# A change to a kernel

A Trainium2 kernel in raw Bass. Each change is traced through the code before it is run; then its result is given, and at the end why.

## The inputs

From the reference program:

~~~python
kernel_name = 'mk_prb_d2_jaxref_r4_6b225a'
~~~

The reference program's inputs, by name, type and shape:

~~~text
L0_attn_x: float32 [2, 2048, 256]
L0_attn_c_attn_w: float32 [256, 768]
L0_attn_c_attn_b: float32 [768]
L0_attn_c_proj_w: float32 [256, 256]
L0_attn_c_proj_b: float32 [256]
L0_ffn_ln_g: float32 [256]
L0_ffn_ln_b: float32 [256]
L0_ffn_abel_w: float32 [256, 256]
L0_ffn_abel_b: float32 [256]
L0_ffn_gate_w_moe: float32 [256, 8]
L0_ffn_gate_b_moe: float32 [8]
L0_ffn_w1: float32 [8, 256, 1024]
L0_ffn_b1: float32 [8, 1024]
L0_ffn_w2: float32 [8, 1024, 256]
L0_ffn_b2: float32 [8, 256]
L0_ffn_gens: float32 [3, 256, 256]
L0_ffn_mix_w: float32 [512, 1]
L0_ffn_mix_b: float32 [1]
L1_attn_in_proj_w: float32 [1024, 256]
L1_attn_conv_w: float32 [512, 1, 4]
L1_attn_conv_b: float32 [512]
L1_attn_x_proj_w: float32 [48, 512]
L1_attn_dt_proj_w: float32 [512, 16]
L1_attn_dt_proj_b: float32 [512]
L1_attn_A_log: float32 [512, 16]
L1_attn_D: float32 [512]
L1_attn_out_proj_w: float32 [256, 512]
L1_ffn_weight: float32 [256, 256]
L1_ffn_alpha: float32 [1]
L1_ffn_bias: float32 [256]
~~~

## The kernel

This version passes the check below. Parts that the changes do not touch are left out, as marked.

~~~python
import math
from contextlib import ExitStack
import concourse.bass as bass
from concourse import mybir
F32 = mybir.dt.float32
BF16 = mybir.dt.bfloat16
I32 = mybir.dt.int32
ALU = mybir.AluOpType
ACT = mybir.ActivationFunctionType
AX = mybir.AxisListType
ds = bass.ds
P = 128
B, S, D = 2, 2048, 256
T = B * S
NT = T // P
KD = D // P
H, HS = 16, 16
# ... lines 18 to 22 left out
CH = 512
TPC = CH // P
NC = T // CH
CPB = S // CH
QT = S // P
HG = 4
NG = B * H // HG
GPB = NG // B
GR = HG * HS
AG = D + E
QPART = (0, 0, 1, 0, 2, 1)
KPART = (0, 1, 0, 2, 0, 1)
ROWS = len(QPART) * HS
FULL = ROWS + 3
MASKED = -1e30
# ... lines 38 to 55 left out
DEEP = 3
class Chain:
    def __init__(self, eng, sem):
        self.eng, self.sem, self.base, self.turn, self.n = eng, sem, 0, 0, 0
    def enter(self, turn):
        self.base, self.n, self.turn = self.base + self.n, 0, turn
    def leave(self, turns, per):
        assert self.n == per, (self.n, per)
        self.base, self.turn, self.n = self.base + turns * per, 0, 0
    def mark(self, ins):
        ins.then_inc(self.sem, 1)
        self.n += 1
        return self.base + self.turn + self.n
    def link(self, ins):
        self.eng.wait_ge(self.sem, self.mark(ins))
# ... lines 71 to 74 left out
MRING = 4
def max_units():
    out = []
    for qc in range(CPB):
        units = [("max", h, t, k0, min(CH, P * (t + 1) - k0)) for h in range(HG)
                 for t in range(TPC * qc, TPC * (qc + 1)) for k0 in range(0, P * (t + 1), CH)]
# ... lines 81 to 84 left out
EU = [(h, qc, kt, max(0, kt * P - qc * CH))
      for qc in range(CPB) for kt in range(TPC * (qc + 1)) for h in range(HG)]
MU = max_units()
NM, NE = len(MU), len(EU)
STEPS = NE // HG
# ... lines 90 to 93 left out
LAST_STEP = [max(n // HG for n in range(NE) if EU[n][1] == qc) for qc in range(CPB)]
def period_plan(with_exp, with_max):
    out, m, late = [], 0, []
    for n in range(NE if with_exp else 0):
        out.append(("score", n))
        if n % HG == HG - 1 and n > HG:
            step = n // HG - 1
# ... lines 101 to 119 left out
KEYS_STEP = max(n // HG for n in range(NE) if EU[n][2] < QT // 2)
# ... lines 121 to 125 left out
def job_table():
# ... lines 127 to 137 left out
    number, bank, before, last = {}, {}, {}, {}
    for i, (job, b) in enumerate(out):
        number[job], bank[job], before[job] = i, b, last.get(b, -1) + 1
        last[b] = i
    return number, bank, before
JOB, BANK, BEFORE = job_table()
HRING, ARING, AHEAD, XRING, BEHIND = 4, 6, 3, 3, 2
LOGEXP = "natural_log_exp_and_others"
TURN = 6 * math.log(2.0)
def build(nc, x, aw, ab, pw, pb, ln_g, ln_b, abel_w, abel_b, gate_w, gate_b, experts, b2, gens, gens_t,
          mix_w, mix_b, in_wt, conv_w, conv_b, xp_wt, dt_wt, dt_b, a_log, dd, out_wt, tern_wt, alpha, tern_b, out):
    with ExitStack() as ctx:
        ctx.enter_context(nc.allow_non_contiguous_dma(reason="vectors of a few hundred elements"))
        def sb(name, shape, dt=F32, at=ctx):
            return at.enter_context(nc.sbuf_tensor(name, shape, dt))
        def sem(name):
            return ctx.enter_context(nc.semaphore(name))
        def dram(name, shape, dt=F32):
            return nc.dram_tensor(name, shape, dt, kind="Internal").ap()
        def row(t):
            return t.rearrange("(a n) -> a n", a=1)
        def cols(t):
            return t.rearrange("(k p) -> p k", p=P)
        def rows(t):
            return t.rearrange("(t p) d -> p t d", p=P)
        def fat(t):
            return t.rearrange("(k p) n -> p k n", p=P)
        qk_d = dram("qk_parts", [3, 2, NG * GR, S], BF16)
        v_d = dram("v_rows", [T, D])
        xr_d = dram("residual_rows", [T, D])
        ab_d = dram("abel_rows", [T, D])
        at_d = dram("attn_rows", [T, D])
        max_d = dram("max_rows", [CPB, 3, HG * CH], BF16)
        x1_d = dram("x1_rows", [T, D])
        x2_d = dram("x2_rows", [T, D])
        xs_d = dram("expert_in", [NBLK * BR, D])
        ys_d = dram("expert_out", [NBLK * BR, YW])
        x1T_d = dram("x1_columns", [P, KD, T])
        dt_d = dram("step_rows", [2, KI, 2, 4, 8, 2, CH])
        ps = ctx.enter_context(nc.psum_tensor("ps", [P, 8, 512], F32))
        idf = sb("idf", [P, P])
        inw = sb("inw", [P, KD, 2 * INNER])
        cw = sb("cw", [P, KI, TAPS])
        cb = sb("cb", [P, KI])
        xpw = sb("xpw", [P, KI, NX])
        dtw = sb("dtw", [2 * NS + RANK, INNER])
        dtb = sb("dtb", [P, KI])
        A = sb("A", [P, KI, NS])
        Dv = sb("Dv", [P, KI])
        outw = sb("outw", [P, KI, D])
        m0 = ExitStack()
        idb = sb("idb", [P, P], BF16, at=m0)
        mask_q = sb("mask_q", [P, P], BF16, at=m0)
        ones_s = sb("ones_s", [P, P], at=m0)
        lng = sb("lng", [P, 2, KD], at=m0)
        slot = sb("slot", [P, NT, TOPK], I32, at=m0)
        wt = sb("wt", [P, TOPK, NT], at=m0)
        eid = sb("eid", [P, NBLK], at=m0)
        eidi = sb("eidi", [P, NBLK], I32, at=m0)
        adot = sb("adot", [P, NT], at=m0)
        rwb = sb("rwb", [P, D], at=m0)
        rot = sb("rot", [P, KD, D], at=m0)
        tbb = sb("tbb", [P, 1, D], at=m0)
        alph = sb("alph", [P, 1], at=m0)
        tw = sb("tw", [P, KD, D], at=m0)
        mixb = sb("mixb", [P, 1], at=m0)
        mixw = sb("mixw", [P, 2, D], at=m0)
        wpj = sb("wpj", [P, KD, D], at=m0)
        m1 = ExitStack()
        ga = sb("ga", [P, NROT, KD, D], at=m1)
        gt = sb("gt", [P, NROT, KD, D], at=m1)
        gb = sb("gb", [P, NROT, KD, D], at=m1)
        er = sb("er", [P, NROT, KD, D], at=m1)
        et = sb("et", [P, NROT, KD, D], at=m1)
        kid = sb("kid", [P, TAYLOR, KD, D], BF16, at=m1)
        nrm = sb("nrm", [P, 8], at=m1)
        nri = sb("nri", [P, 8], I32, at=m1)
        X1 = sb("X1", [P, NT // 2, D], at=m1)
        XN1 = sb("XN1", [P, NT // 2, D], at=m1)
        XN0 = sb("XN0", [P, NT // 2, D], at=m1)
        X0 = sb("X0", [P, NT // 2, D], at=m1)
        st = sb("st", [P, NT, 6], at=m1)
        sm = sb("sm", [P, 12, NT], at=m1)
        wqkv = sb("wqkv", [P, KD, 3 * D], at=m1)
        bqk = sb("bqk", [P, 4], at=m1)
        bvb = sb("bvb", [P, 1, D], at=m1)
        bpj = sb("bpj", [P, 1, D], at=m1)
        wag = sb("wag", [P, KD, AG], at=m1)
        bag = sb("bag", [96, 2, AG], at=m1)
        bag3 = sb("bag3", [96, AG], BF16, at=m1)
        ones_b = sb("ones_b", [96, P], BF16, at=m1)
        x2h = sb("x2h", [P, TPC, D], at=m1)
        xTc = sb("xTc", [P, KD, CH], at=m1)
        x2c = sb("x2c", [P, KD, CH], at=m1)
        qf = sb("qf", [P, 2, CH], at=m1)
        qr = sb("qr", [P, CH], at=m1)
        q3 = sb("q3", [P, 4, 3, CH], BF16, at=m1)
        Vc = sb("Vc", [P, TPC, D], at=m1)
        ABc = sb("ABc", [P, TPC, D], at=m1)
        lgt = sb("lgt", [P, NT, E], at=m1)
        X, XN = (X0, X1), (XN0, XN1)
        abm = et[:, 0:2, :, :].rearrange("p g k n -> p (g k) n")
        rwp, rwd, rwc = gt[:, 0, :, :], gt[:, 1, :, 0:P], gt[:, 2, 0, 0:KD]
        top = sb("top", [P, 6, NT, E], at=m1)
        tri = sb("tri", [P, P], at=m1)
        onet = sb("onet", [P, NT], at=m1)
        run = sb("run", [P, E, NT], at=m1)
        blk = sb("blk", [P, NBLK], at=m1)
        blki = sb("blki", [P, NBLK], I32, at=m1)
        ex = sb("ex", [P, 6, E], at=m1)
        exi = sb("exi", [P, 2, E], I32, at=m1)
        sl = sb("sl", [P, TOPK, NT], at=m1)
        m1.close()
        mw = ExitStack()
        we = sb("we", [P, WRING, EW], at=mw)
        b2b = sb("b2b", [P, WRING, D], at=mw)
        xg = sb("xg", [P, 2, TB, D], at=mw)
        m2 = ExitStack()
        x2g = sb("x2g", [P, TPC, D], at=m2)
        sidx = sb("sidx", [P, TPC, TOPK], I32, at=m2)
        oT = sb("oT", [P, CH], at=m2)
        ao = sb("ao", [P, TPC, GR], at=m2)
        rec = sb("rec", [P, TPC, HG], at=m2)
        mp = sb("mp", [P, CPB, HG, TPC, CPB], at=m2)
# ... lines 262 to 267 stand in the diff
        qk1 = sb("qk1", [P, 2, HG, S], BF16, at=m2)
        vg = sb("vg", [P, 2, QT, HG, 32], at=m2)
        vl = sb("vl", [P, QT, GR], at=m2)
        Pt = sb("Pt", [P, PRING, CH], at=m2)
        qs, ks = [[t[:, w, :, :] for t in (qk0, qk1)] for w in range(2)]
        m2.close()
        m4 = ExitStack()
        sb("gap4", [P, 2048], at=m4)
        xgT = sb("xgT", [P, KD, BR], at=m4)
        hT = sb("hT", [P, KF, BR], at=m4)
        yb = sb("yb", [P, 2, TB, YW], at=m4)
        yp = sb("yp", [P, D], at=m4)
        m4.close()
        w1 = we[:, :, 0:KD * DF].rearrange("p w (k f) -> p w k f", k=KD)
        w2 = we[:, :, KD * DF:KD * DF + KF * D].rearrange("p w (k n) -> p w k n", k=KF)
        b1 = we[:, :, EW - KF:EW]
        mw.close()
        m3 = ExitStack()
        yg = sb("yg", [P, DEEP, TPC, TOPK, YW], at=m3)
        inx = sb("inx", [P, DEEP, 3, TPC, D], at=m3)
        atT = sb("atT", [P, KD, CH], at=m3)
        mot = sb("mot", [P, 2, TPC, D], at=m3)
        moT = sb("moT", [P, KD, CH], at=m3)
        gz = sb("gz", [P, 2, TOPK, TPC], at=m3)
        ge = sb("ge", [P, 2, TPC], at=m3)
        gw = sb("gw", [P, 2, TOPK, TPC], at=m3)
        gm = sb("gm", [P, 2, TPC], at=m3)
        x1c = sb("x1c", [P, TPC, D], at=m3)
        x1s = sb("x1s", [P, TPC, 6], at=m3)
        x1v = sb("x1v", [P, TPC, 2], at=m3)
        x1e = sb("x1e", [P, TPC], at=m3)
        x1l = sb("x1l", [P, TPC], at=m3)
        x1r = sb("x1r", [P, TPC], at=m3)
        x1q = sb("x1q", [P, TPC], at=m3)
# ... lines 302 to 307 left out
        m0.close()
# ... lines 309 to 334 left out
        c_dve, c_act, c_pool, s_const = sem("c_dve"), sem("c_act"), sem("c_pool"), sem("s_const")
# ... lines 336 to 347 left out
        s_top, s_tex = sem("s_top"), sem("s_tex")
# ... lines 349 to 351 left out
        s_full, s_free = sem("s_full"), sem("s_free")
# ... lines 353 to 372 left out
        dtr_base = [16 * 2 * len(QPART) * NG // 2] * 4 + [16 * NG] * 2
# ... lines 374 to 383 left out
        def _(sp):
# ... lines 385 to 408 left out
            def load_stack(g, par, w, part):
                half = slice(part * (S // 2), (part + 1) * (S // 2))
                for c in range(len(QPART)):
                    src = qk_d[(QPART, KPART)[w][c], w, ds(g * GR, GR), half].rearrange("(h d) t -> d h t", h=HG)
                    sp.dma_start((qs, ks)[w][par][c * HS:(c + 1) * HS, :, half], src).then_inc(s_qk[par][part], 16)
# ... lines 414 to 423 left out
            def store_projected(b, c, n):
# ... lines 425 to 434 left out
                sp.dma_start(rows(xr_d)[:, ds(n * TPC, TPC), :], X[b][:, ds(c * TPC, TPC), :]).then_inc(s_xrd, 16)
            with sp.Fori(0, CPB) as c:
# ... lines 437 to 455 left out
            def store_max(g, par, qc):
# ... lines 457 to 459 left out
                sp.dma_start(qs[par][ROWS:FULL, :, qc * CH:(qc + 1) * CH],
                             max_d[qc].rearrange("a (h n) -> a h n", h=HG)).then_inc(s_mrow[qc], 16)
# ... lines 462 to 466 left out
            def period(g, par, plan, base, more, stack):
# ... lines 468 to 472 left out
                for r, u in enumerate(steps):
# ... lines 474 to 476 left out
                    if not more and r == len(steps) - 1:
                        sp.wait_ge(s_sent, NG + 1)
# ... lines 479 to 482 left out
                    if u[0] == "back":
                        sp.wait_ge(s_free, base + (r + 1))
# ... lines 485 to 514 left out
            with sp.Fori(0, NG // 2 - 1) as i:
# ... lines 516 to 518 left out
            period(NG - 2, 0, FULL_PLAN, NM + (NG - 2) * NR, True, False)
            period(NG - 1, 1, LAST_PLAN, NM + (NG - 1) * NR, False, False)
# ... lines 521 to 534 left out
            sp.wait_ge(s_aod, 16 * (NG * CPB + 1))
# ... lines 536 to 616 left out
        def _(pool):
# ... lines 618 to 621 left out
            po.mark(pool.memset(idb[:, :], 0.0))
            po.mark(pool.memset(mask_q[:, :], 0.0))
# ... lines 624 to 626 left out
            for m in (idf, idb):
                pool.affine_select(out=m[:, :], in_=m[:, :], compare_op=ALU.not_equal, fill=1.0, base=0,
                                   pattern=[[-1, P]], channel_multiplier=1).then_inc(s_const, 1)
            pool.affine_select(out=mask_q[:, :], in_=mask_q[:, :], compare_op=ALU.is_ge, fill=MASKED, base=0,
# ... lines 631 to 642 left out
            for n in range(NC):
                own = slice(n % CPB * TPC, (n % CPB + 1) * TPC)
                xr = X[n // CPB][:, own, :]
                pool.wait_ge(s_x2h, n + 1)
                po.link(pool.tensor_tensor(xr, xr, XN[n // CPB][:, own, :], ALU.add))
# ... lines 648 to 654 left out
            for par in range(2):
                pool.memset(ks[par][ROWS:FULL, :, :], 1.0).then_inc(s_stack, 1)
# ... lines 657 to 659 left out
            def spread(g, par):
                pool.wait_ge(s_vl, (g + 1) * 16)
                alone(pool)
                pool.tensor_copy(vg[:, par, :, :, 0:HS], vl[:, :, :].rearrange("p t (h d) -> p t h d", h=HG)).then_inc(s_vg, 1)
            def scatter(c):
                pool.wait_ge(s_x2g, c * 16 + 16)
                alone(pool)
                po.link(pool.tensor_copy(sidx[:, :, :], slot[:, ds(c * TPC, TPC), :]))
# ... lines 668 to 686 left out
            with pool.Fori(0, NG // 2 - 1) as i:
                po.enter(i * 2)
# ... lines 689 to 695 left out
                po.leave(NG // 2 - 1, 2)
            triangles(NG - 2, range(CPB - 1))
            pool.wait_ge(s_pv, (NG - 2) * STEPS + 2)
            spread(NG - 1, 1)
            scatter(NG - 2)
            triangles(NG - 2, (CPB - 1,))
            triangles(NG - 1, range(CPB - 1))
            scatter(NG - 1)
            triangles(NG - 1, (CPB - 1,))
            stage_end(pool, 2)
            stage_end(pool, 3)
            def gather(c):
                for t in range(TPC):
                    for k in range(TOPK):
                        i = c * TPC + t
                        pool.indirect_dma_start(yg[:, c % DEEP, t, k, :], None, ys_d[:, :],
                                                bass.IndirectOffsetOnAxis(ap=slot[:, i, k:k + 1], axis=0)).then_inc(s_yg[c % DEEP], 16)
# ... lines 713 to 805 left out
        def _(act):
            ac = Chain(act, c_act)
            def deviation(h, k):
                own = slice(h * (NT // 2), (h + 1) * (NT // 2))
                act.wait_ge(s_var, 3 * h + k + 1)
                act.activation(sm[:, 6 * k + 3, own], sm[:, 6 * k + 2, own], ACT.Sqrt).then_inc(s_std, 1)
# ... lines 812 to 816 left out
            def abel_gate(n):
                act.wait_ge(s_abm, n + 1)
                for t in range(TPC):
                    i = n * TPC + t
                    ins = act.activation(abm[:, t, :], abm[:, t, :], ACT.Copy, accum_out=adot[:, i:i + 1])
                ins.then_inc(s_adot, 1)
            def first_norm(n):
                act.wait_ge(s_var, 3 * (n // CPB) + 2)
                for t in range(TPC):
                    i = n * TPC + t
                    j = i % (NT // 2)
                    ins = act.activation(XN[n // CPB][:, j, :], X[n // CPB][:, j, :], ACT.Identity, bias=sm[:, 5, i:i + 1], scale=sm[:, 4, i:i + 1])
                ins.then_inc(s_xn, 1)
            def second_norm(n):
# ... lines 831 to 834 left out
                for t in range(TPC):
                    i = n * TPC + t
                    ins = act.activation(x2h[:, t, :], XN[n // CPB][:, i % (NT // 2), :], ACT.Copy, scale=sm[:, 10, i:i + 1])
                ins.then_inc(s_x2h, 1)
            first_norm(0)
            second_norm(0)
            for n in range(NC):
# ... lines 842 to 862 left out
                if n == 2:
                    act.wait_ge(s_nrm, 3)
                    act.activation(gb[:, :, :, :], gt[:, :, :, :], ACT.Copy, scale=nrm[:, 1:2]).then_inc(s_scaled, 1)
                    act.activation(er[:, :, :, :], ga[:, :, :, :], ACT.Copy, scale=nrm[:, 1:2]).then_inc(s_scaled, 1)
            abel_gate(NC - 1)
            def horner(k):
                for g in range(NROT):
                    act.wait_ge(s_hor, (TAYLOR - k) * NROT + g + 1)
                    act.activation(er[:, g, :, :], ps[:, 4 + g, :].rearrange("p (k n) -> p k n", k=KD), ACT.Copy,
                                   scale=1.0 / k).then_inc(s_hev, 1)
# ... lines 873 to 882 left out
                act.activation(et[:, g, :, :], ps[:, 4 + g, :].rearrange("p (k n) -> p k n", k=KD), ACT.Copy).then_inc(s_mie, 1)
            def squared(i, g):
                act.wait_ge(s_sqp, i * NROT + (g + 1))
                act.activation(er[:, g, :, :], ps[:, 4 + g, :].rearrange("p (k n) -> p k n", k=KD), ACT.Copy).then_inc(s_sqe, 1)
            def turned_and_squared(i):
                for g in range(NROT):
                    turned(i, g)
                for g in range(NROT):
                    squared(i, g)
            for i in range(TWICE):
                turned_and_squared(i)
            more = act.value_load(nri[0:1, 1:2], min_val=1, max_val=200)
            with act.Fori(0, more) as i:
                turned_and_squared(i + TWICE)
            turned(more + TWICE, 0)
            act.wait_ge(s_fin, 1)
            act.activation(gb[:, 0, :, :], ps[:, 6, :].rearrange("p (k n) -> p k n", k=KD), ACT.Copy).then_inc(s_fev, 1)
            act.wait_ge(s_fin, 2)
            act.activation(rot[:, :, :], ps[:, 7, :].rearrange("p (k n) -> p k n", k=KD), ACT.Copy).then_inc(s_fev, 1)
            act.wait_ge(s_rw, KD + 1)
            act.activation(rwb[:, :], ps[:, 5, 0:D], ACT.Copy).then_inc(s_rw, 1)
            act.sem_inc(s_exp, NE)
            act.sem_inc(s_oT, 1)
            def evict(g, qc, base, plan):
                act.wait_ge(s_pv, g * STEPS + (LAST_STEP[qc] + 1 + 2))
                before = [r for r, u in enumerate(ring_of(plan)) if u == ("back", qc - 1)]
                act.wait_ge(s_full, base + (before[0] + 1 if before else 0))
                act.activation(oT[:, :], ps[:, 7, :], ACT.Copy).then_inc(s_oT, 1)
            def exps(g, base, plan):
                for n, (h, qc, kt, q0) in enumerate(EU):
                    if n % HG == 0:
                        act.wait_ge(s_pv, g * STEPS + (n // HG + 1))
                    act.wait_ge(s_score, g * NE + (n + 1))
                    act.activation(Pt[:, n % PRING, q0:CH], ps[:, 4 + n % SRING, q0:CH], ACT.Exp, scale=SCALE).then_inc(s_exp, 1)
                    if n % HG == HG - 1 and n // HG - 1 in LAST_STEP:
                        evict(g, EU[n - HG][1], base, plan)
                evict(g, CPB - 1, base, plan)
            with act.Fori(0, NG - 1) as g:
                exps(g, g * NR + NM, FULL_PLAN)
            exps(NG - 1, NM + (NG - 1) * NR, LAST_PLAN)
            stage_end(act, 2)
            def columns(i, k):
                act.wait_ge(s_tp, 2 * i + k + 1)
                act.activation(xgT[:, k, :], ps[:, 5 + k, 0:BR], ACT.Identity,
                               bias=lng[:, 1, k:k + 1], scale=lng[:, 0, k:k + 1]).then_inc(s_xgT, 1)
            def gelu(i, f):
                act.wait_ge(s_hid, i * KF + f + 1)
                act.activation(hT[:, f, :], ps[:, (i * KF + f) % 3, 0:BR], ACT.Gelu, bias=b1[:, i % WRING, f:f + 1]).then_inc(s_gelu, 1)
            for k in range(KD):
                columns(0, k)
            for i in range(NBLK):
                for f in range(KF):
                    gelu(i, f)
                if i + 1 < NBLK:
                    for k in range(KD):
                        columns(i + 1, k)
            stage_end(act, 3)
            act.wait_ge(s_tw, 4 * 16)
            for k in range(KD):
                act.activation(tq[:, k, :], tw[:, k, :], ACT.Abs, accum_out=tsum[:, k:k + 1]).then_inc(s_abs, 1)
            act.preload_act_table_set(LOGEXP)
            def gate_exp(c):
                act.wait_ge(s_gz, c + 1)
                act.activation(ge[:, c % 2, :], gz[:, c % 2, 0, :], ACT.Exp, scale=-1.0).then_inc(s_ge, 1)
            def weighted(c):
                act.wait_ge(s_gw, c + 1)
                if c > 1:
                    act.wait_ge(s_mop, c - 1)
                for t in range(TPC):
                    ins = act.activation(mot[:, c % 2, t, :], yg[:, c % DEEP, t, 0, 0:D], ACT.Copy, scale=gw[:, c % 2, 0, t:t + 1])
                ins.then_inc(s_mo0, 1)
                act.wait_ge(s_ci[c % DEEP], c // DEEP * 48 + 48)
                for t in range(TPC):
                    ab = inx[:, c % DEEP, 1, t, :]
                    ins = act.activation(ab, ab, ACT.Copy, scale=gm[:, c % 2, t:t + 1])
                ins.then_inc(s_abg, 1)
# ... lines 959 to 971 left out
            def deviation_1(c):
                act.wait_ge(s_x1e, c + 1)
                ac.link(act.activation(x1l[:, :], x1e[:, :], ACT.Ln))
                act.activation(x1r[:, :], x1l[:, :], ACT.Exp, scale=-0.5).then_inc(s_x1r, 1)
# ... lines 976 to 997 left out
            ac.link(act.activation(fix[:, 5:6], fix[:, 7:8], ACT.Copy, scale=-1.0))
# ... lines 999 to 1027 left out
            def below_above(m, d):
                t, l = te[:, d, :], tl[:, d, :]
                ac.mark(act.activation(l, t, ACT.Relu, bias=fix[:, 0:1], scale=-1.0))
# ... lines 1031 to 1034 left out
                ac.mark(act.activation(t, t, ACT.Exp, bias=fix[:, 1:2], scale=-1.0))
                ac.settle()
            def logarithm(m, d):
# ... lines 1038 to 1041 left out
                ac.mark(act.activation(q, t, ACT.Square, bias=fix[:, 2:3], scale=1.0 / math.sqrt(3.0)))
# ... lines 1043 to 1064 left out
            def decay(k):
# ... lines 1066 to 1069 left out
                for a in range(2):
                    g = 4 * (2 * hf + a) + i
                    ins = act.activation(dA[:, k % ARING, a, :], dA[:, k % ARING, a, :], ACT.Exp, scale=A[:, d, g:g + 1])
                ins.then_inc(s_dA, 1)
# ... lines 1074 to 1140 left out
        def _(dve):
# ... lines 1142 to 1144 left out
            def moments(h):
                own, v = slice(h * (NT // 2), (h + 1) * (NT // 2)), half_rows(h)
                dve.wait_ge(s_x[h], 16)
                for i in range(NT // 2):
                    dv.mark(dve.bn_stats(st[:, h * (NT // 2) + i, :], X[h][:, i, :]))
                dv.settle()
                dv.link(dve.tensor_tensor(v[0], st[:, own, 1], st[:, own, 4], ALU.add))
                dv.link(dve.tensor_tensor(v[1], st[:, own, 1], st[:, own, 4], ALU.subtract))
                dv.link(dve.tensor_tensor(v[4], v[1], v[1], ALU.mult))
                dv.link(dve.tensor_tensor(v[5], st[:, own, 2], st[:, own, 5], ALU.add))
# ... lines 1155 to 1183 left out
            def norm_scale():
                dve.wait_ge(s_nrm, 2)
                dv.link(dve.tensor_reduce(nrm[:, 0:1], ps[:, 4:6, 0:512], AX.XY, ALU.max))
# ... lines 1187 to 1233 left out
            dve.tensor_reduce(sm[:, 1, :], tmp, AX.X, ALU.add).then_inc(s_top, 1)
# ... lines 1235 to 1240 left out
            dve.wait_ge(s_cnt, 2)
            before = ps[:, 0, 0:NT * E].rearrange("p (t e) -> p t e", e=E)
            total = ps[:, 1, 0:NT * E].rearrange("p (t e) -> p t e", e=E)
            dve.wait_ge(s_pos, 1)
            for e in range(E):
                dv.mark(dve.tensor_tensor_scan(run[:, e, :], onet[:, :], total[:, :, e], 0.0, ALU.mult, ALU.add))
            dv.settle()
            dv.link(dve.tensor_scalar(exi[:, 0, :], run[:, :, NT - 1], float(BR - 1), None, ALU.add))
            dv.link(dve.tensor_single_scalar(exi[:, 1, :], exi[:, 0, :], BR.bit_length() - 1, ALU.logical_shift_right))
            dv.link(dve.tensor_copy(ex[:, 0, :], exi[:, 1, :]))
            dv.link(dve.tensor_tensor_scan(ex[:, 1, :], onet[:, 0:E], ex[:, 0, :], 0.0, ALU.mult, ALU.add))
            dv.link(dve.tensor_tensor(ex[:, 2, :], ex[:, 1, :], ex[:, 0, :], ALU.subtract))
            dv.link(dve.tensor_scalar(ex[:, 3, :], ex[:, 2, :], float(BR), None, ALU.mult))
            dv.link(dve.tensor_tensor(place, before, run[:, :, :].rearrange("p e t -> p t e"), ALU.add))
            dv.link(dve.tensor_tensor(place, place, total, ALU.subtract))
            dv.link(dve.tensor_tensor(place, place, ex[:, 3:4, :].broadcast_to([P, NT, E]), ALU.add))
            for k, sk in enumerate((s0, s1)):
                dv.link(dve.tensor_tensor(tmp, sk, place, ALU.mult))
                dv.link(dve.tensor_reduce(sl[:, k, :], tmp, AX.X, ALU.add))
                dv.link(dve.tensor_copy(slot[:, :, k], sl[:, k, :]))
                dv.link(dve.tensor_copy(wt[:, k, :], sm[:, 4 + k, :]))
            dv.mark(dve.tensor_copy(blk[:, :], blki[:, :]))
            dv.link(dve.memset(eid[:, :], 0.0))
            for e in range(E):
                dv.link(dve.scalar_tensor_tensor(out=eid[:, :], in0=blk[:, :], scalar=ex[:, 1, e:e + 1], in1=eid[:, :],
                                                 op0=ALU.is_ge, op1=ALU.add))
            dv.link(dve.tensor_scalar(eid[:, :], eid[:, :], float(E - 1), None, ALU.min))
            dv.link(dve.tensor_copy(eidi[:, :], eid[:, :]))
            stage_end(dve, 1)
            def ring(gm, gx, base, plan):
                for r, u in enumerate(ring_of(plan)):
                    slot = ps[:, r % MRING, :]
                    dve.wait_ge(s_full, base + (r + 1))
# ... lines 1274 to 1280 stand in the diff
                                              ALU.max, negate=True).then_inc(s_mn, 1)
                            dve.wait_ge(s_mn, gm * CPB + (qc + 1))
                    elif u[0] == "turn":
                        qc = u[1]
                        if plan is not FIRST_PLAN:
                            dve.wait_ge(s_mrow[qc], gm * 16)
                        v = slot[0:HG * TPC, 0:P]
                        dv.link(dve.tensor_copy(n3[:, qc, 0, :], v))
                        dve.tensor_tensor(nr[:, :], v, n3[:, qc, 0, :], ALU.subtract).then_inc(s_free, 1)
                        dve.wait_ge(s_free, base + (r + 1))
                        dv.link(dve.tensor_copy(n3[:, qc, 1, :], nr[:, :]))
                        dve.tensor_tensor(n3[:, qc, 2, :], nr[:, :], n3[:, qc, 1, :], ALU.subtract).then_inc(s_mr, 1)
                        dve.wait_ge(s_mr, gm * CPB + (qc + 1))
                    else:
                        qc = u[1]
                        v = slot[:, 0:CH].rearrange("p (t h c) -> p t h c", t=TPC, h=HG)
                        dv.link(dve.reciprocal(rec[:, :, :], v[:, :, :, HS]))
                        dve.wait_ge(s_aod, gx * (16 * CPB) + (qc + 1) * 16)
                        o = ao[:, :, :].rearrange("p t (h d) -> p t h d", h=HG)
                        r4 = rec[:, :, :].rearrange("p t (h a) -> p t h a", a=1).broadcast_to([P, TPC, HG, HS])
                        dve.tensor_tensor(o, v[:, :, :, 0:HS], r4, ALU.mult).then_inc(s_free, 1)
                        dve.wait_ge(s_free, base + (r + 1))
            ring(0, None, 0, FIRST_PLAN)
            dve.wait_ge(s_fev, 2)
            dv.link(dve.tensor_tensor(rwp, rot[:, :, :], mixw[:, 1:2, :].broadcast_to([P, KD, D]), ALU.mult))
            dv.link(dve.tensor_reduce(rwc, rwp, AX.X, ALU.add))
            for k in range(KD):
                dve.tensor_scalar(rwd[:, k, :], idf[:, :], rwc[:, k:k + 1], None, ALU.mult).then_inc(s_rw, 1)
            dv.straight()
            with dve.Fori(0, NG - 1) as g:
                dv.enter(g * 12)
                ring(g + 1, g, g * NR + NM, FULL_PLAN)
                dv.leave(NG - 1, 12)
            ring(None, NG - 1, NM + (NG - 1) * NR, LAST_PLAN)
            stage_end(dve, 2)
            def result(i, t):
                par, n = i % 2, TB * i + t
                y = yb[:, par, t, 0:D]
                dve.wait_ge(s_dn, n + 1)
                if i > 1:
                    dve.wait_ge(s_ys[par], 16 * (i // 2))
                dve.tensor_tensor(y, ps[:, 3 + t, 0:D], b2b[:, i % WRING, :], ALU.add).then_inc(s_yr, 1)
                dve.wait_ge(s_yr, n + 1)
                dv.link(dve.tensor_tensor(yp[:, :], y, rwb[:, :], ALU.mult))
                dve.tensor_reduce(yb[:, par, t, D:YW], yp[:, :], AX.X, ALU.add).then_inc(s_yb, 1)
            dv.straight()
            for i in range(NBLK):
                for t in range(TB):
                    result(i, t)
            stage_end(dve, 3)
            dv.straight()
            dve.wait_ge(s_abs, 2)
            dve.tensor_tensor(tsum[:, 2:3], tsum[:, 0:1], tsum[:, 1:2], ALU.add).then_inc(s_tern, 1)
            dve.wait_ge(s_tern, 2)
            dv.link(dve.tensor_scalar(tsum[:, 3:4], ps[:, 3, 0:1], 0.7 / (D * D), None, ALU.mult))
            dv.link(dve.tensor_scalar(tsum[:, 4:5], tsum[:, 3:4], -1.0, None, ALU.mult))
            dv.mark(dve.tensor_scalar(tq[:, :, :], tw[:, :, :], tsum[:, 3:4], None, ALU.is_gt))
            dv.link(dve.tensor_scalar(tw[:, :, :], tw[:, :, :], tsum[:, 4:5], None, ALU.is_lt))
            dv.link(dve.tensor_tensor(tw[:, :, :], tq[:, :, :], tw[:, :, :], ALU.subtract))
            dve.tensor_scalar(tw[:, :, :], tw[:, :, :], alph[:, 0:1], None, ALU.mult).then_inc(s_tern, 1)
            def gate_in(c):
                dve.wait_ge(s_yg[c % DEEP], (c // DEEP + 1) * (16 * TPC * TOPK))
                z = gz[:, c % 2, :, :]
                dv.link(dve.tensor_tensor(z, yg[:, c % DEEP, :, :, D].rearrange("p t k -> p k t"), wt[:, :, c * TPC:(c + 1) * TPC], ALU.mult))
                dv.link(dve.tensor_tensor(z[:, 0, :], z[:, 0, :], z[:, 1, :], ALU.add))
                dve.scalar_tensor_tensor(out=z[:, 0, :], in0=z[:, 0, :], scalar=mixb[:, 0:1], in1=adot[:, c * TPC:(c + 1) * TPC],
                                         op0=ALU.add, op1=ALU.add).then_inc(s_gz, 1)
            def gate_out(c):
                dve.wait_ge(s_ge, c + 1)
                g, e = gm[:, c % 2, :], ge[:, c % 2, :]
# ... lines 1351 to 1358 left out
            def moe(c):
                dve.wait_ge(s_mo0, c + 1)
                for t in range(TPC):
                    m = mot[:, c % 2, t, :]
                    ins = dve.scalar_tensor_tensor(out=m, in0=yg[:, c % DEEP, t, 1, 0:D], scalar=gw[:, c % 2, 1, t:t + 1],
                                                   in1=m, op0=ALU.mult, op1=ALU.add)
                ins.then_inc(s_mo, 1)
# ... lines 1366 to 1380 left out
            def normed(c):
# ... lines 1382 to 1388 left out
                for t in range(TPC):
                    ins = dve.tensor_scalar(x1n[:, t, :], x1c[:, t, :], x1v[:, t, 0:1], x1q[:, t:t + 1], ALU.subtract, ALU.mult)
                    dv.mark(ins)
# ... lines 1392 to 1426 left out
            dv.link(dve.tensor_scalar(A[:, :, :], A[:, :, :], -1.0, MASKED, ALU.mult, ALU.max))
# ... lines 1428 to 1437 left out
            def scan(k, a):
# ... lines 1439 to 1447 left out
                ins = dve.tensor_tensor_scan(hh[:, k % HRING, a, :], dA[:, k % ARING, a, :], ps[:, 2 * (k % XRING) + a, :],
                                             start, ALU.mult, ALU.add)
                if a:
                    ins.then_inc(s_h, 1)
# ... lines 1452 to 1467 left out
        def _(pe):
            def mm(o, lhsT, rhs, start=True, stop=True, **kw):
                return pe.matmul(o, lhsT, rhs, start=start, stop=stop, **kw)
            def half(bank, m):
                return ps[:, bank, m * D:(m + 1) * D]
            pe.wait_ge(s_const, 5 + TAYLOR)
            def norms():
                pe.wait_ge(s_nrm, 1)
                pe.wait_ge(s_qf, 2 * 4 + 2)
                for g in range(NROT + 1):
                    for k in range(KD):
                        last = mm(half(4 + g // 2, g % 2), ones_s[:, :], gb[:, min(g, NROT - 1), k, :], k == 0, k == KD - 1)
                last.then_inc(s_nrm, 1)
            def horner(k, g):
# ... lines 1482 to 1484 left out
                for m in range(KD):
                    mm(half(b, m), idb[:, :], kid[:, k - 1, m, :], True, False)
                    if k == TAYLOR:
                        last = mm(half(b, m), idf[:, :], er[:, g, m, :], False, True)
                    else:
                        for j in range(KD):
                            last = mm(half(b, m), gb[:, g, j, m * P:(m + 1) * P], er[:, g, j, :], False, j == KD - 1)
# ... lines 1492 to 1503 left out
            def square(i, g):
                pe.wait_ge(s_mie, i * NROT + (g + 1))
                for m in range(KD):
                    for j in range(KD):
                        last = mm(half(4 + g, m), et[:, g, j, m * P:(m + 1) * P], er[:, g, j, :], j == 0, j == KD - 1)
                last.then_inc(s_sqp, 1)
            def squares():
                more = pe.value_load(nri[0:1, 1:2], min_val=1, max_val=200)
                with pe.Fori(0, more) as i:
# ... lines 1513 to 1519 left out
            def rotation():
                for m in range(KD):
                    for j in range(KD):
                        last = mm(half(6, m), er[:, 1, j, m * P:(m + 1) * P], et[:, 0, j, :], j == 0, j == KD - 1)
                last.then_inc(s_fin, 1)
                pe.wait_ge(s_fev, 1)
                for m in range(KD):
                    for j in range(KD):
                        last = mm(half(7, m), gb[:, 0, j, m * P:(m + 1) * P], er[:, 2, j, :], j == 0, j == KD - 1)
                last.then_inc(s_fin, 1)
                pe.wait_ge(s_rw, KD)
                for k in range(KD):
                    last = mm(ps[:, 5, k * P:(k + 1) * P], ones_s[:, :], rwd[:, k, :])
# ... lines 1533 to 1538 left out
            for n in range(NC):
# ... lines 1540 to 1555 left out
                for m in range(4):
                    pe.wait_ge(s_qf, n * 4 + (m + 1))
                    for k in range(KD):
                        last = mm(ps[:, 4 + m % 2, :], wqkv[:, k, m * P:(m + 1) * P], xTc[:, k, :], k == 0, k == KD - 1)
# ... lines 1560 to 1562 left out
                for t in range(TPC):
                    o = ps[:, t, 0:AG]
                    for k in range(KD):
                        mm(o, x2c[:, k, t * P:(t + 1) * P], wag[:, k, :], k == 0, False)
                    last = mm(o, ones_b[0:65, :], bag3[0:65, :], False, True)
# ... lines 1568 to 1571 left out
                for t in range(TPC):
                    o = half(6 + t // 2, t % 2)
                    for k in range(KD):
                        last = mm(o, xTc[:, k, t * P:(t + 1) * P], wqkv[:, k, 2 * D:3 * D], k == 0, k == KD - 1)
# ... lines 1576 to 1587 left out
            mm(ps[:, 0, 0:NT * E], tri[:, :], both)
            mm(ps[:, 1, 0:NT * E], ones_s[:, :], both).then_inc(s_cnt, 1)
# ... lines 1590 to 1594 left out
            def attention(g, gm, base, plan, par, loads, between=()):
                r, done = 0, 0
                for step, u in enumerate(plan):
                    while done < len(between) and done * (len(plan) - 4) < (step - 1) * len(between):
                        work, args = between[done]
                        work(*args)
                        done += 1
                    if u[0] == "score":
                        n = u[1]
                        h, qc, kt, q0 = EU[n]
                        if n == 0 or EU[n - 1][1] != qc:
                            pe.wait_ge(s_mrow[qc], g * 16 + 16)
                        back = n - SRING if n >= SRING else max(k for k in range(NE) if k % SRING == n) - NE
                        pe.wait_ge(s_exp, g * NE + (back + 1 + NE))
                        o = ps[:, 4 + n % SRING, q0:CH]
                        mm(o, ks[par][0:FULL, h, kt * P:(kt + 1) * P],
                           qs[par][0:FULL, h, qc * CH + q0:(qc + 1) * CH]).then_inc(s_score, 1)
                        continue
                    if u[0] == "pv":
                        p = u[1]
                        _, qc, kt, q0 = EU[HG * p]
                        if kt >= TPC * qc:
                            pe.wait_ge(s_tri, g * ND + (DIAGONAL.index(HG * p) + HG))
                        else:
                            pe.wait_ge(s_exp, g * NE + (HG * (p + 1) + NE))
                        if p == 0:
                            pe.wait_ge(s_vg, g + 1)
                        if kt == 0:
                            pe.wait_ge(s_oT, g * CPB + (qc + 1))
                        for h in range(HG):
                            last = mm(ps[32 * h:32 * h + 32, 7, q0:CH], vg[:, par, kt, h, :], Pt[:, (HG * p + h) % PRING, q0:CH],
                                      kt == 0, kt == TPC * (qc + 1) - 1, tile_position=(0, 32 * h))
                        last.then_inc(s_pv, 1)
                        continue
                    bank = r % MRING
                    if base + r >= MRING:
                        pe.wait_ge(s_free, base + (r - MRING + 1))
                    if u[0] == "max":
                        _, h, t, k0, n = u
                        if (h, t, k0) in ((0, 0, 0), (0, QT // 2, 0)):
                            pe.wait_ge(s_qk[1 - par][t // (QT // 2)], loads)
                        diagonal = k0 + n == P * (t + 1)
                        last = mm(ps[:, bank, 0:n], qs[1 - par][0:ROWS, h, t * P:(t + 1) * P],
                                  ks[1 - par][0:ROWS, h, k0:k0 + n], True, not diagonal)
                        if diagonal:
                            last = mm(ps[:, bank, n - P:n], idb[:, :], mask_q[:, :], False, True)
                    elif u[0] == "turn":
                        pe.wait_ge(s_mn, gm * CPB + (u[1] + 1))
                        last = pe.transpose(ps[0:HG * TPC, bank, 0:P], mn[:, u[1], :], idf[:, :])
                    else:
                        pe.wait_ge(s_oT, g * CPB + (u[1] + 2))
                        for t in range(TPC):
                            last = pe.transpose(ps[:, bank, t * P:(t + 1) * P], oT[:, t * P:(t + 1) * P], idf[:, :])
                    last.then_inc(s_full, 1)
                    r += 1
            series = [(horner, (k, g)) for k in range(SPLIT - 1, 0, -1) for g in range(NROT)]
            series += [(first_mirror, (g,)) for g in range(NROT)] + [(square, (0, g)) for g in range(NROT)]
            for i in range(1, TWICE):
                series += [(mirror, (i, g)) for g in range(NROT)] + [(square, (i, g)) for g in range(NROT)]
            attention(None, 0, 0, FIRST_PLAN, 1, 192, series)
            squares()
            rotation()
            pe.wait_ge(s_stack, 2)
            for g in range(NG - 1):
                attention(g, g + 1, NM + g * NR, FULL_PLAN, g % 2, 192 * ((g + 1) // 2 + 1))
            attention(NG - 1, None, NM + (NG - 1) * NR, LAST_PLAN, 1, None)
            stage_end(pe, 2)
            def rows_in(i, k):
                pe.wait_ge(s_xg[i % 2], i // 2 * 16 + 16)
                if i:
                    pe.wait_ge(s_xgT, KD * i)
                for t in range(TB):
                    last = pe.transpose(ps[:, 5 + k, t * P:(t + 1) * P], xg[:, i % 2, t, k * P:(k + 1) * P], idf[:, :])
                last.then_inc(s_tp, 1)
            def hidden(i, f):
                n = i * KF + f
                if f == 0:
                    pe.wait_ge(s_we[i % WRING], i // WRING * 32 + 32)
                    pe.wait_ge(s_xgT, KD * (i + 1))
                if n > 2:
                    pe.wait_ge(s_gelu, n - 2)
                for k in range(KD):
                    last = mm(ps[:, n % 3, 0:BR], w1[:, i % WRING, k, f * P:(f + 1) * P], xgT[:, k, :], k == 0, k == KD - 1)
                last.then_inc(s_hid, 1)
            def down(i, t):
                if i:
                    pe.wait_ge(s_yr, TB * (i - 1) + t + 1)
                for f in range(KF):
                    if t == 0:
                        pe.wait_ge(s_gelu, i * KF + f + 1)
                    last = mm(ps[:, 3 + t, 0:D], hT[:, f, t * P:(t + 1) * P], w2[:, i % WRING, f, :], f == 0, f == KF - 1)
# ... lines 1686 to 1712 left out
            def project(c):
# ... lines 1714 to 1717 left out
                for t in range(TPC):
                    o = half(4 + t // 2, t % 2)
                    for k in range(KD):
                        mm(o, atT[:, k, t * P:(t + 1) * P], wpj[:, k, :], k == 0, False)
                    for k in range(KD):
                        last = mm(o, moT[:, k, t * P:(t + 1) * P], rot[:, k, :], False, k == KD - 1)
# ... lines 1724 to 1732 left out
            def ternary(c):
                pe.wait_ge(s_x1T, c + 1)
                for t in range(TPC):
                    o = half(6 + t // 2, t % 2)
                    for k in range(KD):
                        last = mm(o, x1T[:, k, t * P:(t + 1) * P], tw[:, k, :], k == 0, k == KD - 1)
                last.then_inc(s_tout, 1)
            pe.wait_ge(s_tern, 1)
            mm(ps[:, 3, 0:1], ones_s[:, :], tsum[:, 2:3]).then_inc(s_tern, 1)
# ... lines 1742 to 1760 left out
            def project_x(m, d):
# ... lines 1762 to 1764 left out
                for i in range(KD):
                    last = mm(o, inw[:, i, d * P:(d + 1) * P], xin[:, m % 2, i, :], i == 0, i == KD - 1)
                last.then_inc(s_jfull, 1)
            def conv(m, d, part):
                o = begin(f"c{d}", m)
                if part == 0:
                    pe.wait_ge(s_jfree, JOB[f"x{d}", m] + 1)
                for j in (2 * part, 2 * part + 1):
                    last = mm(o, Cd[:, d, j, :], xraw[:, d, j:j + CH], j == 0, j == TAPS - 1)
                if part == 1:
                    last.then_inc(s_jfull, 1)
            def project_xp(m, part):
                o = begin("xp", m)
                pe.wait_ge(s_xs, m + 1)
                for d in (2 * part, 2 * part + 1):
                    last = mm(o[0:NX, :], xpw[:, d, :], xs[:, m % 2, d, :], d == 0, d == KI - 1)
                if part == 1:
                    last.then_inc(s_jfull, 1)
            def project_dt(m, d):
                o = begin(f"dt{d}", m)
                pe.wait_ge(s_jfree, JOB["xp", m] + 1)
                mm(o, dtw[2 * NS:, d * P:(d + 1) * P], xps[2 * NS:, :], tile_position=(2 * NS, 0)).then_inc(s_jfull, 1)
            def spread_BC(m, w):
                o = begin("BC"[w], m)
                mm(o, pickBC[:, w, :], xps[0:2 * NS, :]).then_inc(s_jfull, 1)
            def project_z(m, d):
                o = begin(f"z{d}", m)
                for i in range(KD):
                    last = mm(o, inw[:, i, INNER + d * P:INNER + (d + 1) * P], xin[:, m % 2, i, :], i == 0, i == KD - 1)
                last.then_inc(s_jfull, 1)
            def output(n, a, t):
# ... lines 1796 to 1798 left out
                for d in range(KI):
                    last = mm(o, zs[:, n % 2, d, (2 * a + t) * P:(2 * a + t + 1) * P], outw[:, d, :], d == 0, d == KI - 1)
                if t == 1:
                    last.then_inc(s_jfull, 1)
            def spread_dtx(k):
# ... lines 1804 to 1806 left out
                for j in range(4):
                    r = 32 * j
                    last = mm(ps[:, 2 * ((k + j // 2) % XRING) + j % 2, :], pick8[r:r + 32, i, :], dtx[r:r + 32, par, d, :],
                              tile_position=(r, 0))
                last.then_inc(s_dxb, 2)
            def reduce(p):
                n, par, d, i, hf = unit_of(2 * p)
                if i == 0:
                    pe.wait_ge(s_yz, p // 4)
                    mm(ps[:, 6, :], Dd[:, d, :], xs[:, par, d, :], True, False)
                pe.wait_ge(s_Ch, 2 * p + 2)
                for j in range(4):
                    last = mm(ps[32 * j:32 * j + 32, 6, :], fold[:, i, :], Ch[:, (2 * p + j // 2) % 6, j % 2, :], False, i == 3,
# ... lines 1820 to 1904 left out
~~~

## The check

Each version is built for the chip and then run in the instruction-level simulator with its race detector on. The run must end, and the outputs must be finite and agree with the reference within bounds. A version can fail by a data race, a semaphore race, a deadlock, NaN or inf, wrong values, a read of memory that it has not written, or a refusal by the build. The simulator fills memory that was never written with NaN and refuses most reads of bytes that still belong to an earlier tile.

## Change 1, to the kernel above

~~~diff
--- before.py
+++ after.py
@@ -262,6 +262,7 @@
         mn = sb("mn", [P, CPB, HG * TPC], at=m2)
         n3 = sb("n3", [HG * TPC, CPB, 3, P], BF16, at=m2)
         nr = sb("nr", [HG * TPC, P], at=m2)
+        nr2 = sb("nr2", [P, CH], at=m2)
         zero = sb("zero", [P, 1, D], at=m2)
         sb("gap", [P, 1056], at=m2)
         qk0 = sb("qk0", [P, 2, HG, S], BF16, at=m2)
@@ -1274,7 +1275,7 @@
                     if u[0] == "max":
                         _, h, t, k0, n = u
                         qc = t // TPC
-                        dve.tensor_reduce(mp[:, qc, h, t % TPC, k0 // CH:k0 // CH + 1], slot[:, 0:n], AX.X, ALU.max).then_inc(s_free, 1)
+                        dve.tensor_tensor_reduce(out=slot[:, 0:n], in0=slot[:, 0:n], in1=nr2[:, 0:n], scale=1.0, scalar=MASKED, op0=ALU.add, op1=ALU.max, accum_out=mp[:, qc, h, t % TPC, k0 // CH:k0 // CH + 1]).then_inc(s_free, 1)
                         if (h, t) == (HG - 1, TPC * (qc + 1) - 1) and k0 + n == P * (t + 1):
                             dve.wait_ge(s_free, base + (r + 1))
                             dve.tensor_reduce(mn[:, qc, :], mp[:, qc, :, :, 0:qc + 1].rearrange("p h t w -> p (h t) w"), AX.X,
~~~

### Trace

1. The diff, in order.
   - Hunk 1 adds `nr2 = sb("nr2", [P, CH], at=m2)`, float32, 512 elements or 2048 bytes per partition, placed after `nr` and before `zero`. All later m2 buffers (`zero`, `gap`, `qk0`, `qk1`, `vg`, `vl`, `Pt`) move up by 2048 bytes.
   - Hunk 2 replaces the "max" unit's `tensor_reduce` of `slot[:, 0:n]` by `tensor_tensor_reduce` with `in0=slot[:, 0:n]`, `in1=nr2[:, 0:n]`, add then max, `out=slot[:, 0:n]`, and `accum_out` in the same `mp` column. The `then_inc(s_free, 1)` stays.

2. Who writes `nr2`? The name occurs at its allocation and as `in1`. The diff adds no memset and no DMA into it. The omitted lines belong to the earlier kernel, which had no name `nr2`, and the diff shows all added lines. So nothing writes it under that name.

3. Can its bytes hold data of another buffer? `m1.close()` runs before `mw` and `m2` are allocated, so m2 buffers lie over m1 addresses. The first use of `nr2` is `ring(0, None, 0, FIRST_PLAN)`, right after `stage_end(dve, 1)`. The bytes there are either never written (NaN) or left by an m1 tensor such as `X0`, `XN0` or `er`. The base address cannot be formed from the printed lines, since WRING, EW, TB and others are left out. In both cases the read is of memory not written for this tile.

4. First trip. With r = 0, `slot = ps[:, 0, :]`; unit ("max", 0, 0, 0, 128) gives n = 128. The wait `s_full >= 1` orders the PE write of the bank before the read. `in1 = nr2[:, 0:128]` is read with no writer. A middle trip, t = 4, k0 = 0, gives n = 512 and reads all of `nr2`; the last trip of a group, t = 15, k0 = 1536, again reads 512. Every trip meets the same unwritten bytes.

5. Is the operand set legal? One tensor input is in PSUM and one in SBUF, within the rule of the Trainium skill's PSUM page that a VectorE instruction takes at most one PSUM tensor input. The output is float32 in PSUM, 4-byte, so the write rule holds. `out` equals `in0` exactly, at 1x because of PSUM and float32. `scale` and `scalar` are immediates. Shapes agree: [128, n] three times and [128, 1] for `mp`. Nothing printed refuses this.

6. Does the new PSUM write race with PE? PE waits `s_free >= base + r - MRING + 1` before reusing bank r % 4, and that increment is attached to the new instruction, so the write is ordered as the read was. For n less than 512 the written columns are the same as those read. The later "turn" and "back" units overwrite their bank through PE with start set. This closes.

7. Is there a race between the read of `nr2` and late m1 accesses at the same address? FIRST_PLAN runs while `horner`, `mirror` and `squared` still use `er`, `et`, `gb`, `kid` and ACT writes `er` and `et`. The `sb("gap", [P, 1056])` line, 4224 bytes, apparently keeps the qk stacks clear of some live m1 buffers. Those m1 buffers are `ga`, `gt`, `gb`, `er`, `et`, `kid`, the first of m1, and the first five are NROT*KD*D*4 bytes each. If NROT is 3 (`ps[:, 4:6]` holds four halves, NROT + 1), each is 6144 bytes, and five plus `kid` exceed 30 KiB. The m2 region begins after `we`, `b2b` and `xg`, whose sizes are partly hidden. An overlap of `nr2` with live rotation buffers cannot be settled; such an overlap would be a possible race, yet the unwritten read stands on every schedule.

8. Space and the shift. The growth is 2 KiB; the total and the m2 end cannot be formed from the printed lines, `Pt` depending on a hidden PRING. The 2048-byte shift of `qk0` moves it upward, away from the early m1 buffers that `gap` guards against, but towards later ones such as `X1`, `XN1`, whose stage-1 releases lie in hidden lines. `sp` loads the stack halves through `load_stack` early, before the stage's end, with waits not printed. A shifted address could meet a buffer still in use; this remains open.

9. What would the value be if stale bytes were accepted? `mp` would hold max(score + stale), feeding `mn`, then `n3` and the extra score rows. With NaN fill the result would be wrong; with stale finite data the softmax shift would be off, though it cancels unless exponentials overflow or all underflow. The check names the read itself as a failure, ahead of these results.

10. Weighing. The read of `nr2` without a writer is certain at the first "max" unit and precedes any output. A race from the shifted layout, or a race against a live m1 buffer, is only possible. The forecast is a read of memory never written or still holding another tile's data.

Verdict before the run: it reads memory that it has not written, or goes out of bounds (chance of passing: 3 in 100).

### Result

The version failed with a data race.

~~~text
RaceCondition: Single-core race (core 0)
WRITE(sm) without proper synchronization with prior op WRITE(qk0) that updates s_qk01 to 112, but this WRITE only waited on s_qk01 >= 0. The prior op is SDMA packets on HWDGE queue of SP (qSPDynamicHW) engines 0,1,2,3,4,5,6,7,8,9,10,11,12,13,14,15 (#102 on engine 0).
Prior Instruction I-226 :  SP DMACopy out=[dt.bfloat16@qk0_set+9216:[[16384, 16], [2048, 4], [1, 1024]]] in=[dt.bfloat16@qk_parts_set+1049600:[[2048, 16], [32768, 4], [1, 1024]]] queue=qSPDynamicHW mode=Copy oob_is_err=True cce_op=AluOpType.bypass single_packet=False ant_dge_precooked=True  update:S[s_qk01]+=16
Current Instruction I-10642 : DVE TensorReduce wait:S[c_dve]>=186 out=[dt.float32@sm_set+32:[[384, 128], [1, 32]]] in=[dt.float32@top_set+256:[[1536, 128], [8, 32], [1, 8]]] op=AluOpType.add axis=AxisListType.X  update:S[s_top]++1
~~~

## Trying a fix

The message has a DVE `tensor_reduce` writing `sm[:, 1, :]` while the SP copy I-226 into `qk0` is unordered before it; the copy raises `s_qk01` to 112 and the DVE waited on none of it. Element 9216 of a 16384-element row is `ks[0]`, heads from token 1024, so this is `load_stack` with part 1, running before stage 1 ends. Its last byte is the end of `qk0`. `XN0` and `X0` hold 32768 bytes, as `qk0` does, and `st` and `sm` follow them; likely `gap` puts `qk0` there. The allocation of `nr2` lifted it by 2048 bytes, into `sm`. Step 8 left this open. A repair can return `qk0` to its address: take the 512 floats out of `gap`, behind `zero`, so that no older buffer moves. Step 4's unwritten read also stands and needs a zero fill.

~~~diff
--- before.py
+++ after.py
@@ -263,7 +263,7 @@
         n3 = sb("n3", [HG * TPC, CPB, 3, P], BF16, at=m2)
         nr = sb("nr", [HG * TPC, P], at=m2)
+        zero = sb("zero", [P, 1, D], at=m2)
         nr2 = sb("nr2", [P, CH], at=m2)
-        zero = sb("zero", [P, 1, D], at=m2)
-        sb("gap", [P, 1056], at=m2)
+        sb("gap", [P, 1056 - CH], at=m2)
         qk0 = sb("qk0", [P, 2, HG, S], BF16, at=m2)
         qk1 = sb("qk1", [P, 2, HG, S], BF16, at=m2)
@@ -1302,4 +1302,6 @@
                         dve.tensor_tensor(o, v[:, :, :, 0:HS], r4, ALU.mult).then_inc(s_free, 1)
                         dve.wait_ge(s_free, base + (r + 1))
+            dve.wait_ge(s_full, 1)
+            dv.link(dve.memset(nr2[:, :], 0.0))
             ring(0, None, 0, FIRST_PLAN)
             dve.wait_ge(s_fev, 2)
~~~

Every buffer but `nr2` regains its old address, since 2048 plus 2176 bytes make the old 4224, so the total is unchanged. The fill precedes every "max" unit, and its `dv.link` lies outside the loop that asserts 12 marks. Adding zero leaves the maxima as they were. The new risk is the fill itself: it writes former gap bytes, likely the end of `XN1`, whose last readers must be ordered by `stage_end(dve, 1)` or `s_full`. The semantics of the reduce are the other risk. Chance of passing: 82 in 100.

The patched version passed the check.

The pass confirms that with `qk0` back at its old address and `nr2` filled, no fault shows; the patched version was not run on a chip. It cures both the overlap and the unwritten read, keeps the whole change, and spends only 2048 bytes of `gap`. That `gap` puts `qk0` on `XN0` and `X0`, and that the filled bytes end `XN1`, are guesses at left-out lines. `dve.wait_ge(s_full, 1)` repeats the first wait of `ring` and was not tested alone.

## Why change 1 failed

The rule, from the race message: an engine's write over bytes that an earlier DMA writes must be ordered after that DMA's completion, for instance by a wait on its count or through another engine that has waited on it. Before the change no such wait was needed, because the early stack loads and `sm` shared no bytes. The unwritten read has its own rule, from the check: a version can fail by a read of memory that it has not written, and most reads of bytes that still belong to an earlier tile are refused.

A chip would be harmed: the bytes are shared, and the Trainium skill's DMA page makes the completion semaphore the available ordering. Either key data or `sm` is overwritten (not run). A wait on DVE alone would not cure this: the `sm` write would then destroy key data that the attention still reads, so the buffers have to be apart, or the copy has to wait for the last use of `sm`.

The trace in hindsight. Step 8 went wrong. It saw that "the 2048-byte shift of `qk0` moves it upward", named `X1` and `XN1`, and left the matter open. The allocation order `X1`, `XN1`, `XN0`, `X0`, `st`, `sm` points to the end of `qk0` instead: 2048 exceeds the 768 bytes of `st`, and `sm` is used until late in stage 1. Step 7's guess that `gap` keeps the stacks clear of `ga` to `kid` does not fit either, and step 8 built on it. The overlap with `sm` puts `qk0` near the start of `XN0`, with `X1` and `XN1` (32768 bytes) between it and those buffers, so the push moved it away from `X1` and `XN1`, not towards them. By the same layout `nr2`, which ends 3200 bytes below the old start of `qk0`, lay in `XN1`, and not in any of the tensors that step 3 gives as examples.

Step 10 then ranked the unwritten `nr2` read first because it is certain. It also had to be placed in time: `ring(0, None, 0, FIRST_PLAN)` comes after `stage_end(dve, 1)`, while the `sm` reduce stands before it on the same queue, so the race is met first. The missing writer of steps 2 to 4 is a real second fault, not reached by the failing run; the patched version supplies the writer with `dve.memset(nr2[:, :], 0.0)`.

To carry over. When a buffer is added ahead of others in a region laid over an earlier, still active stage, work out which older buffers the shifted ends now reach and whether an early DMA fills them. Then compare program order before ranking that against an unwritten read.
